# A change to a kernel

A Trainium2 kernel in Tile for eight cores. Each change is traced through the code before it is run; then its result is given, and at the end why.

## The inputs

From the reference program:

~~~python
kernel_name = 'mk_audio_tower_d1_tok_audfeat768_r4_c40f69'
~~~

The reference program's inputs, by name, type and shape, before any split over the cores:

~~~text
x: bfloat16 [64, 256, 192]
L0_tok_Wq: bfloat16 [8, 16]
L0_tok_bq: bfloat16 [8]
L0_tok_Wkv: bfloat16 [16, 16]
L0_tok_bkv: bfloat16 [8]
L0_attn_Wq: bfloat16 [192, 768]
L0_attn_Wk: bfloat16 [192, 192]
L0_attn_Wv: bfloat16 [192, 192]
L0_attn_Wo: bfloat16 [768, 192]
L0_ffn_in_weight: bfloat16 [768, 192]
L0_ffn_in_bias: bfloat16 [768]
L0_ffn_out_weight: bfloat16 [768, 192]
~~~

## The kernel

This version passes the check below.

~~~python
import numpy as np
import ml_dtypes
from concourse import mybir
import concourse.bass as bass
BF = mybir.dt.bfloat16
F32 = mybir.dt.float32
A = mybir.AluOpType
AF = mybir.ActivationFunctionType
X = mybir.AxisListType.X
N_LOC, D, T, HID = 8, 192, 128, 768
NH, NKV, HD = 12, 3, 64
ATTN_SCALE = float((HD * 4 / 12) ** (-0.5))
TOK_SCALE = float(1.0 / np.sqrt(np.float32(D)))
GN = 4
NG = N_LOC // GN
def input_shard_spec():
    return {"x": (("core_a", "core_b", "hbm"), None, None)}
def _tables():
    p = np.arange(128)
    ident = np.eye(128, dtype=np.float32)
    same = (p[:, None] // 8) == (p[None, :] // 8)
    mask = np.where(same, 0.0, -1e30).astype(np.float32)
    bd = ((p[:, None] // 16) == np.arange(8)[None, :]).astype(np.float32)
    inv = 1.0 / (10000.0 ** (np.arange(0, HD, 2, dtype=np.float32) / HD))
    fr = np.outer(np.arange(T, dtype=np.float32), inv.astype(np.float32)).astype(np.float32)
    cos, sin = np.cos(fr), np.sin(fr)
    ck = np.concatenate([cos, cos], 1)
    sk = np.concatenate([sin, -sin], 1)
    cq = np.concatenate([ck, ck], 1).T
    sq = np.concatenate([-sk, -sk], 1).T
    sel = np.zeros((128, 24), np.float32)
    sel[:24] = np.eye(24)
    oh = (p[:, None] % 8 == np.arange(8)[None, :]).astype(np.float32)
    ones = np.ones((128, 1), np.float32)
    parts = [sel, bd, oh, ones, ident, mask, cq, sq, ck, sk]
    offs, o = [], 0
    for a in parts:
        offs.append((o, o + a.shape[1]))
        o += a.shape[1]
    return np.concatenate(parts, 1).astype(ml_dtypes.bfloat16), offs, offs[5][1]
def kernel(tc, ins, outs):
    nc = tc.nc
    V, S, P, PE = nc.vector, nc.scalar, nc.gpsimd, nc.tensor
    x, out = ins["x"], outs[0]
    tab, offs, split = _tables()
    cst = nc.inline_tensor(tab, name="cst_tab")
    from contextlib import ExitStack
    with ExitStack() as es:
        cp = es.enter_context(tc.sbuf_pool(name="const", bufs=1))
        wk = es.enter_context(tc.sbuf_pool(name="work", bufs=2))
        ps = es.enter_context(tc.psum_pool(name="ps", bufs=4))
        pbig = es.enter_context(tc.psum_pool(name="pbig", bufs=2))
        def bank(shape, dt=F32):
            return ps.tile(shape, dt, name="mm", tag="mm")
        wsmall = cp.tile([24, 16], BF, name="wsmall")
        nc.sync.dma_start(out=wsmall[0:8, :], in_=ins["L0_tok_Wq"][:, :])
        nc.scalar.dma_start(out=wsmall[8:24, :], in_=ins["L0_tok_Wkv"][:, :])
        ct = cp.tile([128, split], BF, name="ct")
        nc.sync.dma_start(out=ct[:], in_=cst[:, 0:split])
        xs = cp.tile([128, N_LOC, 2, D], BF, name="xs")
        def load_x(a, b):
            nc.sync.dma_start(out=xs[:, a:b], in_=x[a:b].rearrange("n (h p) d -> p n h d", h=2))
        b_b = cp.tile([128, 2, 8], BF, name="b_b")
        nc.scalar.dma_start(out=b_b[:, 0], in_=ins["L0_tok_bq"][None, :].broadcast_to([128, 8]))
        nc.scalar.dma_start(out=b_b[:, 1], in_=ins["L0_tok_bkv"][None, :].broadcast_to([128, 8]))
        load_x(0, 1)
        load_x(1, 2)
        load_x(2, 4)
        wq = cp.tile([96, 2, HID], BF, name="wq")
        nc.scalar.dma_start(out=wq[:], in_=ins["L0_attn_Wq"][:, :].rearrange("(c p) f -> p c f", c=2))
        wkv = cp.tile([96, 2, 384], BF, name="wkv")
        nc.scalar.dma_start(out=wkv[:, :, 0:192], in_=ins["L0_attn_Wk"][:, :].rearrange("(c p) f -> p c f", c=2))
        nc.scalar.dma_start(out=wkv[:, :, 192:384], in_=ins["L0_attn_Wv"][:, :].rearrange("(c p) f -> p c f", c=2))
        ct2 = cp.tile([128, tab.shape[1] - split], BF, name="ct2")
        nc.scalar.dma_start(out=ct2[:], in_=cst[:, split:])
        load_x(4, 8)
        wo = cp.tile([128, 6, D], BF, name="wo")
        nc.scalar.dma_start(out=wo[:], in_=ins["L0_attn_Wo"][:, :].rearrange("(p c) f -> p c f", p=128))
        win = cp.tile([128, 6, D], BF, name="win")
        nc.scalar.dma_start(out=win[:], in_=ins["L0_ffn_in_weight"][:, :].rearrange("(p c) f -> p c f", p=128))
        wout = cp.tile([128, 6, D], BF, name="wout")
        nc.scalar.dma_start(out=wout[:], in_=ins["L0_ffn_out_weight"][:, :].rearrange("(p c) f -> p c f", p=128))
        binr = cp.tile([128, 6], BF, name="binr")
        nc.scalar.dma_start(out=binr[:], in_=ins["L0_ffn_in_bias"][:].rearrange("(p c) -> p c", p=128))
        sel, bd, oh, ones, ident, mask = [ct[:, a:b] for a, b in offs[:6]]
        cq, sq, ck, sk = [ct2[:, a - split:b - split] for a, b in offs[6:]]
        eps = cp.tile([128, 1], F32, name="eps")
        V.memset(eps[:], 1e-5)
        S.preload_act_table_set("natural_log_exp_and_others")
        bw_ps = bank([128, 24])
        wrep = cp.tile([24, 8, 16], BF, name="wrep")
        V.tensor_copy(wrep[:], wsmall[:, :][:, None, :].broadcast_to([24, 8, 16]))
        PE.matmul(bw_ps[:], lhsT=wrep[:].rearrange("p b t -> p (b t)"), rhs=sel[0:24, :], start=True, stop=True)
        bdqk = cp.tile([128, 2, 64], BF, name="bdqk")
        bdv = cp.tile([128, 64], BF, name="bdv")
        bdm = bd[:, :, None].broadcast_to([128, 8, 8])
        for j, (dst, sc) in enumerate(((bdqk[:, 0], TOK_SCALE), (bdqk[:, 1], 1.0), (bdv[:], 1.0))):
            V.scalar_tensor_tensor(dst.rearrange("p (b s) -> p b s", s=8),
                                   bw_ps[:, j * 8:(j + 1) * 8][:, None, :].broadcast_to([128, 8, 8]),
                                   sc, bdm, A.mult, A.mult)
        bqs = cp.tile([128, 8, 8], F32, name="bqs")
        V.tensor_scalar(bqs[:], b_b[:, 0][:, None, :].broadcast_to([128, 8, 8]), TOK_SCALE, None, A.mult)
        bcf = cp.tile([128, 2], F32, name="bcf")
        bsel = cp.tile([128, 2, 8], F32, name="bsel")
        V.tensor_tensor(bsel[:], b_b[:], oh[:, None, :].broadcast_to([128, 2, 8]), A.mult)
        V.tensor_reduce(bcf[:], bsel[:], X, A.add)
        V.tensor_scalar(bcf[:, 0:1], bcf[:, 0:1], TOK_SCALE, None, A.mult)
        h_all = cp.tile([128, N_LOC, D], BF, name="h_all")
        h2 = cp.tile([128, N_LOC, D], BF, name="h2")
        rcp = cp.tile([128, N_LOC, NH], F32, name="rcp")
        t1 = cp.tile([128, 6, N_LOC, T], BF, name="t1")
        t2 = cp.tile([128, 6, N_LOC, T], BF, name="t2")
        kT = cp.tile([128, N_LOC, 2, NKV, T], BF, name="kT")
        va = cp.tile([128, N_LOC, NKV, 65], BF, name="va")
        V.memset(va[:, :, :, 64:65], 1.0)
        z2T = cp.tile([96, 2, N_LOC, T], BF, name="z2T")
        o_sb = cp.tile([128, N_LOC, D], BF, name="o_sb")
        every = cp.tile([128, 8, N_LOC, D], BF, name="every")
        winT = cp.tile([96, 2, HID], BF, name="winT")
        binT = cp.tile([128, 6], F32, name="binT")
        def layer_norm_T(src, g, dst):
            st = wk.tile([128, GN, 6], F32, name="st")
            mv = wk.tile([128, GN, 2], F32, name="mv")
            rs = wk.tile([128, GN], F32, name="rs")
            z = wk.tile([128, GN, D], BF, name="z")
            for i in range(GN):
                V.bn_stats(st[:, i], src(i))
            for i in range(GN):
                V.bn_aggr(mv[:, i], st[:, i])
            S.activation(rs[:], mv[:, :, 1], AF.Ln, bias=eps[:])
            S.activation(rs[:], rs[:], AF.Exp, scale=-0.5)
            for i in range(GN):
                P.tensor_scalar(z[:, i], src(i), mv[:, i, 0:1], rs[:, i:i + 1], A.subtract, A.mult)
            tp = bank([96, 2, GN, T], BF)
            for i in range(GN):
                for c in range(2):
                    PE.transpose(tp[:, c, i], z[:, i, c * 96:(c + 1) * 96], ident)
            V.tensor_copy(dst, tp[:])
        def stage_a(g):
            L = bank([128, GN, T])
            qkT = []
            q_sb, v_sb = [], []
            for i in range(GN):
                n = g * GN + i
                qk = bank([96, 2, 2, 128])
                for hf in range(2):
                    for c in range(2):
                        PE.matmul(qk[:, c, hf], lhsT=xs[:, n, hf, c * 96:(c + 1) * 96],
                                  rhs=bdqk[:].rearrange("p a b -> p (a b)"), start=True, stop=True)
                qT = wk.tile([96, 2, 128], BF, name="qT", bufs=4)
                kTt = wk.tile([96, 2, 128], BF, name="kTt", bufs=4)
                qk4 = qk[:].rearrange("p c h f -> p (c h) f")
                V.tensor_tensor(qT[:].rearrange("p c (h f) -> p (c h) f", h=2), qk4[:, :, 0:64],
                                bqs[0:96].rearrange("p b s -> p (b s)")[:, None, :].broadcast_to([96, 4, 64]), A.add)
                S.copy(kTt[:].rearrange("p c (h f) -> p (c h) f", h=2), qk4[:, :, 64:128])
                qkT.append((qT, kTt))
                qv = bank([128, 2, D])
                for hf in range(2):
                    PE.matmul(qv[hf * 64:(hf + 1) * 64, 0], lhsT=bdqk[:, 0], rhs=xs[:, n, hf], start=True, stop=True)
                    PE.matmul(qv[hf * 64:(hf + 1) * 64, 1], lhsT=bdv[:], rhs=xs[:, n, hf], start=True, stop=True)
                q = wk.tile([128, D], F32, name="q", bufs=4)
                v = wk.tile([128, D + 1], BF, name="v", bufs=4)
                S.activation(q[:], qv[:, 0], AF.Identity, bias=bcf[:, 0:1])
                S.activation(v[:, 0:D], qv[:, 1], AF.Identity, bias=bcf[:, 1:2])
                V.memset(v[:, D:D + 1], 1.0)
                q_sb.append(q)
                v_sb.append(v)
                PE.matmul(L[:, i], lhsT=ident, rhs=mask, start=True, stop=False)
                for c in range(2):
                    PE.matmul(L[:, i], lhsT=qT[:, c], rhs=kTt[:, c], start=False, stop=c == 1)
            nm = wk.tile([128, GN], BF, name="nm")
            V.tensor_reduce(nm[:], L[:], X, A.max, negate=True)
            LT = bank([128, GN, T])
            for i in range(GN):
                qT, kTt = qkT[i]
                PE.matmul(LT[:, i], lhsT=ident, rhs=mask, start=True, stop=False)
                for c in range(2):
                    PE.matmul(LT[:, i], lhsT=kTt[:, c], rhs=qT[:, c], start=False, stop=False)
                PE.matmul(LT[:, i], lhsT=nm[:, i:i + 1].broadcast_to([128, 128]), rhs=ident, start=False, stop=True)
            pT = wk.tile([128, GN, T], BF, name="pT")
            S.activation(pT[:], LT[:], AF.Exp)
            for j in range(GN // 2):
                av = bank([128, 2, 256])
                rc = wk.tile([128, 2], F32, name="rc")
                for e in range(2):
                    PE.matmul(av[:, e, 0:D + 1], lhsT=pT[:, 2 * j + e], rhs=v_sb[2 * j + e][:], start=True, stop=True)
                V.reciprocal(rc[:], av[:, :, D])
                for e in range(2):
                    V.scalar_tensor_tensor(h_all[:, g * GN + 2 * j + e], av[:, e, 0:D], rc[:, e:e + 1],
                                           q_sb[2 * j + e][:], A.mult, A.add)
        def stage_b(g):
            zT = wk.tile([96, 2, GN, T], BF, name="zT")
            layer_norm_T(lambda i: h_all[:, g * GN + i], g, zT[:])
            gs = slice(g * GN, (g + 1) * GN)
            kb = wk.tile([128, GN, NKV, HD], BF, name="kb")
            for i in range(GN):
                n = g * GN + i
                kv = bank([128, 384])
                for c in range(2):
                    PE.matmul(kv[:], lhsT=zT[:, c, i], rhs=wkv[:, c], start=c == 0, stop=c == 1)
                S.copy(kb[:, i], kv[:, 0:192].rearrange("p (g d) -> p g d", g=NKV))
                S.copy(va[:, n, :, 0:64], kv[:, 192:384].rearrange("p (g d) -> p g d", g=NKV))
            k1 = wk.tile([128, GN * NKV, HD], BF, name="k1")
            k2 = wk.tile([128, GN * NKV, HD], BF, name="k2")
            kr = wk.tile([128, GN * NKV, 160], BF, name="kr")
            kbf = kb[:].rearrange("p n g d -> p (n g) d")
            M = GN * NKV
            V.tensor_tensor(k1[:], kbf, ck[:, None, :].broadcast_to([128, M, HD]), A.mult)
            for a in range(2):
                b = 1 - a
                V.tensor_tensor(k2[:, :, a * 32:(a + 1) * 32], kbf[:, :, b * 32:(b + 1) * 32],
                                sk[:, None, a * 32:(a + 1) * 32].broadcast_to([128, M, 32]), A.mult)
            V.tensor_tensor(kr[:, :, 0:128].rearrange("p m (c d) -> p m c d", c=2),
                            k1[:, :, None, :].broadcast_to([128, M, 2, HD]),
                            k2[:, :, None, :].broadcast_to([128, M, 2, HD]), A.add)
            V.tensor_tensor(kr[:, :, 128:160], k1[:, :, 0:32], k2[:, :, 0:32], A.add)
            for i in range(GN):
                n = g * GN + i
                kp = bank([128, 2, NKV, T], BF)
                for w in range(2):
                    for kvh in range(NKV):
                        PE.transpose(kp[:, w, kvh], kr[:, i * NKV + kvh, w * 32:w * 32 + 128], ident)
                V.tensor_copy(kT[:, n], kp[:])
            qb = wk.tile([128, 6, GN, T], BF, name="qb")
            for c in range(6):
                qp = bank([128, GN, T])
                for cc in range(2):
                    PE.matmul(qp[:], lhsT=wq[:, cc, c * 128:(c + 1) * 128], rhs=zT[:, cc], start=cc == 0, stop=cc == 1)
                S.copy(qb[:, c], qp[:])
                V.tensor_tensor(t1[:, c, gs], qb[:, c], cq[:, None, :].broadcast_to([128, GN, T]), A.mult)
                V.tensor_tensor(t2[:, c, gs], qb[:, c], sq[:, None, :].broadcast_to([128, GN, T]), A.mult)
        tts = (t1, t2)
        def exp_scores(dst, src):
            S.activation(dst, src, AF.Exp, scale=ATTN_SCALE)
        def score_mm(dst, n, kvh, w, last):
            for par in range(2):
                r = slice(par * 64, par * 64 + 64)
                PE.matmul(dst[:, par], lhsT=kT[r, n, w, kvh],
                          rhs=tts[w][r, 2 * kvh:2 * kvh + 2, n], start=w == 0, stop=last)
        def fast_scores(pe_t, units):
            sp = pbig.tile([128, 2, len(units), 2 * T], F32, name="sc", tag="sc")
            for u, (n, kvh) in enumerate(units):
                for w in range(2):
                    score_mm(sp[:, :, u], n, kvh, w, w == 1)
            exp_scores(pe_t[:].rearrange("p a u j k -> p a u (j k)"), sp[:])
        def safe_scores(pe_t, units):
            for u, (n, kvh) in enumerate(units):
                nmh = wk.tile([128, 2, 2], BF, name="nmh")
                mp = pbig.tile([128, 2, 512], F32, name="sc_m", tag="sc")
                for j in range(2):
                    for w in range(2):
                        for par in range(2):
                            r = slice(par * 64, par * 64 + 64)
                            PE.matmul(mp[:, par, j * T:(j + 1) * T], lhsT=tts[w][r, 2 * kvh + j, n],
                                      rhs=kT[r, n, w, kvh], start=w == 0, stop=w == 1)
                V.tensor_reduce(nmh[:], mp[:, :, 0:2 * T].rearrange("p a (j k) -> p a j k", j=2), X, A.max, negate=True)
                sp = pbig.tile([128, 2, 512], F32, name="sc_s", tag="sc")
                for w in range(2):
                    score_mm(sp[:, :, 0:2 * T], n, kvh, w, False)
                for par in range(2):
                    for j in range(2):
                        PE.matmul(sp[:, par, j * T:(j + 1) * T],
                                  lhsT=nmh[:, par, j:j + 1].broadcast_to([128, 128]), rhs=ident,
                                  start=False, stop=j == 1)
                exp_scores(pe_t[:, :, u].rearrange("p a j k -> p a (j k)"), sp[:, :, 0:2 * T])
        def attend(n0, scores):
            units = [(n0 + i, kvh) for i in range(2) for kvh in range(NKV)]
            pts = []
            for a in range(0, 6, 2):
                pe_t = wk.tile([128, 2, 2, 2, T], BF, name="pe_t", bufs=6)
                scores(pe_t, units[a:a + 2])
                pts.append(pe_t)
            for i in range(2):
                n = n0 + i
                osb = wk.tile([128, NH, HD], BF, name="osb")
                for hh in range(2):
                    op = bank([128, 6, 65])
                    for k in range(6):
                        h = hh * 6 + k
                        kvh, j, par = h // 4, (h % 4) // 2, h % 2
                        u = i * NKV + kvh
                        PE.matmul(op[:, k], lhsT=pts[u // 2][:, par, u % 2, j], rhs=va[:, n, kvh], start=True, stop=True)
                    hs = slice(hh * 6, hh * 6 + 6)
                    V.reciprocal(rcp[:, n, hs], op[:, :, 64])
                    V.tensor_tensor(osb[:, hs], op[:, :, 0:64], rcp[:, n, hs][:, :, None].broadcast_to([128, 6, 64]), A.mult)
                otp = bank([128, 6, T], BF)
                of = osb[:].rearrange("p a d -> p (a d)").rearrange("p (m c) -> p c m", c=6)
                for c in range(6):
                    PE.transpose(otp[:, c], of[:, c], ident)
                ot = wk.tile([128, 6, T], BF, name="ot")
                S.copy(ot[:], otp[:])
                wp = bank([128, D])
                for c in range(6):
                    PE.matmul(wp[:], lhsT=ot[:, c], rhs=wo[:, c], start=c == 0, stop=c == 5)
                V.tensor_tensor(h2[:, n], h_all[:, n], wp[:], A.add)
        def out_of_range(g):
            r = rcp[:, g * GN:(g + 1) * GN].rearrange("p n h -> p (n h)")
            ext = wk.tile([128, 2], F32, name="ext")
            bad = wk.tile([128, 1], BF, name="bad")
            V.tensor_reduce(ext[:, 0:1], r, X, A.max)
            V.tensor_reduce(ext[:, 1:2], r, X, A.min)
            V.tensor_scalar(ext[:, 1:2], ext[:, 1:2], 1e-30, None, A.is_lt)
            V.scalar_tensor_tensor(bad[:], ext[:, 0:1], 1e20, ext[:, 1:2], A.is_gt, A.max)
            bp = bank([128, 1])
            PE.matmul(bp[:], lhsT=bad[:].broadcast_to([128, 128]), rhs=ones, start=True, stop=True)
            fl = cp.tile([1, 1], mybir.dt.int32, name=f"fl{g}")
            V.tensor_copy(fl[:], bp[0:1, :])
            return nc.values_load(fl[0:1, 0:1], min_val=0, max_val=128)
        def finish_attention(g):
            layer_norm_T(lambda i: h2[:, g * GN + i], g, z2T[:, :, g * GN:(g + 1) * GN])
        def guard(g, flag):
            with tc.If(flag != 0):
                for i in range(0, GN, 2):
                    attend(g * GN + i, safe_scores)
                finish_attention(g)
        def ffn_prep():
            for half in range(2):
                tp = bank([96, 6, 128], BF)
                for c in range(6):
                    PE.transpose(tp[:, c], win[:, c, half * 96:(half + 1) * 96], ident)
                V.tensor_copy(winT[:, half], tp[:].rearrange("p c f -> p (c f)"))
            V.tensor_copy(binT[:], binr[:])
        def ffn(g):
            gs = slice(g * GN, (g + 1) * GN)
            hs = wk.tile([128, 6, GN, T], BF, name="hs")
            for c in range(6):
                hp = bank([128, GN, T])
                for cc in range(2):
                    PE.matmul(hp[:], lhsT=winT[:, cc, c * 128:(c + 1) * 128], rhs=z2T[:, cc, gs], start=cc == 0, stop=cc == 1)
                S.activation(hs[:, c], hp[:], AF.Gelu, bias=binT[:, c:c + 1])
            for i in range(GN):
                n = g * GN + i
                fp = bank([128, D])
                for c in range(6):
                    PE.matmul(fp[:], lhsT=hs[:, c, i], rhs=wout[:, c], start=c == 0, stop=c == 5)
                V.tensor_tensor(o_sb[:, n], h2[:, n], fp[:], A.add)
        stage_a(0)
        stage_a(1)
        stage_b(0)
        stage_b(1)
        ffn_prep()
        flags = []
        for g in range(NG):
            for i in range(0, GN, 2):
                attend(g * GN + i, fast_scores)
            flags.append(out_of_range(g))
            finish_attention(g)
        for g in range(NG):
            guard(g, flags[g])
            ffn(g)
        with tc.collective(replica_groups=[list(range(8))], shared_outs=[every[:]], sems=1) as cc:
            (recv,) = cc.sems
            cc.remote_dma_broadcast_einops(every[:], o_sb[:], remote_sem=recv, repeat="R p n f -> S p R n f")
            cc.wait_inc(recv, 16, acquire=[every[:]])
        for r in range(8):
            nc.sync.dma_start(out=out[r * 8:(r + 1) * 8].rearrange("n p f -> p n f"), in_=every[:, r])
~~~

## The check

Each version is built for the chip and then run in the instruction-level simulator with its race detector on. The run must end, and the outputs must be finite and agree with the reference within bounds. A version can fail by a data race, a semaphore race, a deadlock, NaN or inf, wrong values, a read of memory that it has not written, or a refusal by the build. The simulator fills memory that was never written with NaN and refuses most reads of bytes that still belong to an earlier tile. Tile gives a tile its slot at its first write; tiles of one tag take their slots in the order in which the code first writes them, while other ready work may be reordered; a deadlock over slots is found when the kernel is built. The race detector takes semaphore waits and drains, with what follows from them, as order. Queue order serves between TensorE's matmuls and transposes, except in the row-tile case below; on another engine it does not order a compute instruction's write after an earlier compute instruction's read, whatever the distance. It also counts as data races, when nothing orders them, two engines on one PSUM bank and 32-partition quadrant, reads included; two matmuls from different row tiles of one tiling mode into one bank and quadrant; and two Pool instructions in which different Q7 cores both read or both write the same 16 partitions, the cores being counted from each operand's start partition. A wait on an engine's compute instruction covers its earlier compute instructions. Most reads of SBUF or PSUM bytes last written under another tensor's name are refused, padding included.

## Change 1, to the kernel above

~~~diff
--- before.py
+++ after.py
@@ -12,7 +12,6 @@
 ATTN_SCALE = float((HD * 4 / 12) ** (-0.5))
 TOK_SCALE = float(1.0 / np.sqrt(np.float32(D)))
 GN = 4
-NG = N_LOC // GN
 def input_shard_spec():
     return {"x": (("core_a", "core_b", "hbm"), None, None)}
 def _tables():
@@ -113,122 +112,122 @@
         kT = cp.tile([128, N_LOC, 2, NKV, T], BF, name="kT")
         va = cp.tile([128, N_LOC, NKV, 65], BF, name="va")
         V.memset(va[:, :, :, 64:65], 1.0)
-        z2T = cp.tile([96, 2, N_LOC, T], BF, name="z2T")
+        z2T = cp.tile([97, 2, N_LOC, T], BF, name="z2T")
         o_sb = cp.tile([128, N_LOC, D], BF, name="o_sb")
         every = cp.tile([128, 8, N_LOC, D], BF, name="every")
-        winT = cp.tile([96, 2, HID], BF, name="winT")
-        binT = cp.tile([128, 6], F32, name="binT")
-        def layer_norm_T(src, g, dst):
-            st = wk.tile([128, GN, 6], F32, name="st")
-            mv = wk.tile([128, GN, 2], F32, name="mv")
-            rs = wk.tile([128, GN], F32, name="rs")
-            z = wk.tile([128, GN, D], BF, name="z")
-            for i in range(GN):
-                V.bn_stats(st[:, i], src(i))
-            for i in range(GN):
-                V.bn_aggr(mv[:, i], st[:, i])
-            S.activation(rs[:], mv[:, :, 1], AF.Ln, bias=eps[:])
+        winT = cp.tile([97, 2, HID], BF, name="winT")
+        mhalf = cp.tile([128, 1], F32, name="mhalf")
+        P.memset(mhalf[:], -0.5)
+        def ln_stats(src):
+            st = wk.tile([128, 6], F32, name="st", bufs=4)
+            mv = wk.tile([128, 2], F32, name="mv", bufs=6)
+            V.bn_stats(st[:], src)
+            V.bn_aggr(mv[:], st[:])
+            return mv
+        def ln_transpose(z, dst, rows=96):
+            tp = bank([96, 2, T], BF)
+            for c in range(2):
+                PE.transpose(tp[:, c], z[:, c * 96:(c + 1) * 96], ident)
+            V.tensor_copy(dst, tp[:])
+        ctx = [dict() for _ in range(N_LOC)]
+        def a1(n):
+            c_ = ctx[n]
+            qk = bank([96, 2, 2, 128])
+            for hf in range(2):
+                for c in range(2):
+                    PE.matmul(qk[:, c, hf], lhsT=xs[:, n, hf, c * 96:(c + 1) * 96],
+                              rhs=bdqk[:].rearrange("p a b -> p (a b)"), start=True, stop=True)
+            qT = wk.tile([96, 2, 128], BF, name="qT", bufs=4)
+            kTt = wk.tile([96, 2, 128], BF, name="kTt", bufs=4)
+            qk4 = qk[:].rearrange("p c h f -> p (c h) f")
+            V.tensor_tensor(qT[:].rearrange("p c (h f) -> p (c h) f", h=2), qk4[:, :, 0:64],
+                            bqs[0:96].rearrange("p b s -> p (b s)")[:, None, :].broadcast_to([96, 4, 64]), A.add)
+            S.copy(kTt[:].rearrange("p c (h f) -> p (c h) f", h=2), qk4[:, :, 64:128])
+            qv = bank([128, 2, D])
+            for hf in range(2):
+                for w, wgt in enumerate((bdqk[:, 0], bdv[:])):
+                    PE.matmul(qv[hf * 64:(hf + 1) * 64, w], lhsT=wgt, rhs=xs[:, n, hf], start=True, stop=True)
+            q = wk.tile([128, D], BF, name="q", bufs=5)
+            v = wk.tile([128, D + 1], BF, name="v", bufs=5)
+            S.activation(q[:], qv[:, 0], AF.Identity, bias=bcf[:, 0:1])
+            S.activation(v[:, 0:D], qv[:, 1], AF.Identity, bias=bcf[:, 1:2])
+            P.memset(v[:, D:D + 1], 1.0)
+            c_.update(qT=qT, kTt=kTt, q=q, v=v)
+        def a2(n):
+            c_ = ctx[n]
+            L = bank([128, T])
+            PE.matmul(L[:], lhsT=ident, rhs=mask, start=True, stop=False)
+            for c in range(2):
+                PE.matmul(L[:], lhsT=c_["qT"][:, c], rhs=c_["kTt"][:, c], start=False, stop=c == 1)
+            nm = wk.tile([128, 1], BF, name="nm", bufs=4)
+            V.tensor_reduce(nm[:], L[:], X, A.max, negate=True)
+            c_.update(nm=nm)
+        def a3(n):
+            c_ = ctx[n]
+            LT = bank([128, T])
+            PE.matmul(LT[:], lhsT=ident, rhs=mask, start=True, stop=False)
+            for c in range(2):
+                PE.matmul(LT[:], lhsT=c_["kTt"][:, c], rhs=c_["qT"][:, c], start=False, stop=False)
+            PE.matmul(LT[:], lhsT=c_["nm"][:].broadcast_to([128, 128]), rhs=ident, start=False, stop=True)
+            pT = wk.tile([128, T], BF, name="pT", bufs=4)
+            S.activation(pT[:], LT[:], AF.Exp)
+            c_.update(pT=pT)
+        def a4(n):
+            c_ = ctx[n]
+            av = bank([128, D + 1])
+            rc = wk.tile([128, 1], F32, name="rc", bufs=4)
+            PE.matmul(av[:], lhsT=c_["pT"][:], rhs=c_["v"][:], start=True, stop=True)
+            V.reciprocal(rc[:], av[:, D:D + 1])
+            V.scalar_tensor_tensor(h_all[:, n], av[:, 0:D], rc[:], c_["q"][:], A.mult, A.add)
+            mv = ln_stats(h_all[:, n])
+            rs = wk.tile([128, 1], F32, name="rs", bufs=4)
+            S.activation(rs[:], mv[:, 1:2], AF.Ln, bias=eps[:])
             S.activation(rs[:], rs[:], AF.Exp, scale=-0.5)
-            for i in range(GN):
-                P.tensor_scalar(z[:, i], src(i), mv[:, i, 0:1], rs[:, i:i + 1], A.subtract, A.mult)
-            tp = bank([96, 2, GN, T], BF)
-            for i in range(GN):
-                for c in range(2):
-                    PE.transpose(tp[:, c, i], z[:, i, c * 96:(c + 1) * 96], ident)
-            V.tensor_copy(dst, tp[:])
-        def stage_a(g):
-            L = bank([128, GN, T])
-            qkT = []
-            q_sb, v_sb = [], []
-            for i in range(GN):
-                n = g * GN + i
-                qk = bank([96, 2, 2, 128])
-                for hf in range(2):
-                    for c in range(2):
-                        PE.matmul(qk[:, c, hf], lhsT=xs[:, n, hf, c * 96:(c + 1) * 96],
-                                  rhs=bdqk[:].rearrange("p a b -> p (a b)"), start=True, stop=True)
-                qT = wk.tile([96, 2, 128], BF, name="qT", bufs=4)
-                kTt = wk.tile([96, 2, 128], BF, name="kTt", bufs=4)
-                qk4 = qk[:].rearrange("p c h f -> p (c h) f")
-                V.tensor_tensor(qT[:].rearrange("p c (h f) -> p (c h) f", h=2), qk4[:, :, 0:64],
-                                bqs[0:96].rearrange("p b s -> p (b s)")[:, None, :].broadcast_to([96, 4, 64]), A.add)
-                S.copy(kTt[:].rearrange("p c (h f) -> p (c h) f", h=2), qk4[:, :, 64:128])
-                qkT.append((qT, kTt))
-                qv = bank([128, 2, D])
-                for hf in range(2):
-                    PE.matmul(qv[hf * 64:(hf + 1) * 64, 0], lhsT=bdqk[:, 0], rhs=xs[:, n, hf], start=True, stop=True)
-                    PE.matmul(qv[hf * 64:(hf + 1) * 64, 1], lhsT=bdv[:], rhs=xs[:, n, hf], start=True, stop=True)
-                q = wk.tile([128, D], F32, name="q", bufs=4)
-                v = wk.tile([128, D + 1], BF, name="v", bufs=4)
-                S.activation(q[:], qv[:, 0], AF.Identity, bias=bcf[:, 0:1])
-                S.activation(v[:, 0:D], qv[:, 1], AF.Identity, bias=bcf[:, 1:2])
-                V.memset(v[:, D:D + 1], 1.0)
-                q_sb.append(q)
-                v_sb.append(v)
-                PE.matmul(L[:, i], lhsT=ident, rhs=mask, start=True, stop=False)
-                for c in range(2):
-                    PE.matmul(L[:, i], lhsT=qT[:, c], rhs=kTt[:, c], start=False, stop=c == 1)
-            nm = wk.tile([128, GN], BF, name="nm")
-            V.tensor_reduce(nm[:], L[:], X, A.max, negate=True)
-            LT = bank([128, GN, T])
-            for i in range(GN):
-                qT, kTt = qkT[i]
-                PE.matmul(LT[:, i], lhsT=ident, rhs=mask, start=True, stop=False)
-                for c in range(2):
-                    PE.matmul(LT[:, i], lhsT=kTt[:, c], rhs=qT[:, c], start=False, stop=False)
-                PE.matmul(LT[:, i], lhsT=nm[:, i:i + 1].broadcast_to([128, 128]), rhs=ident, start=False, stop=True)
-            pT = wk.tile([128, GN, T], BF, name="pT")
-            S.activation(pT[:], LT[:], AF.Exp)
-            for j in range(GN // 2):
-                av = bank([128, 2, 256])
-                rc = wk.tile([128, 2], F32, name="rc")
-                for e in range(2):
-                    PE.matmul(av[:, e, 0:D + 1], lhsT=pT[:, 2 * j + e], rhs=v_sb[2 * j + e][:], start=True, stop=True)
-                V.reciprocal(rc[:], av[:, :, D])
-                for e in range(2):
-                    V.scalar_tensor_tensor(h_all[:, g * GN + 2 * j + e], av[:, e, 0:D], rc[:, e:e + 1],
-                                           q_sb[2 * j + e][:], A.mult, A.add)
-        def stage_b(g):
-            zT = wk.tile([96, 2, GN, T], BF, name="zT")
-            layer_norm_T(lambda i: h_all[:, g * GN + i], g, zT[:])
-            gs = slice(g * GN, (g + 1) * GN)
-            kb = wk.tile([128, GN, NKV, HD], BF, name="kb")
-            for i in range(GN):
-                n = g * GN + i
-                kv = bank([128, 384])
-                for c in range(2):
-                    PE.matmul(kv[:], lhsT=zT[:, c, i], rhs=wkv[:, c], start=c == 0, stop=c == 1)
-                S.copy(kb[:, i], kv[:, 0:192].rearrange("p (g d) -> p g d", g=NKV))
-                S.copy(va[:, n, :, 0:64], kv[:, 192:384].rearrange("p (g d) -> p g d", g=NKV))
-            k1 = wk.tile([128, GN * NKV, HD], BF, name="k1")
-            k2 = wk.tile([128, GN * NKV, HD], BF, name="k2")
-            kr = wk.tile([128, GN * NKV, 160], BF, name="kr")
-            kbf = kb[:].rearrange("p n g d -> p (n g) d")
-            M = GN * NKV
-            V.tensor_tensor(k1[:], kbf, ck[:, None, :].broadcast_to([128, M, HD]), A.mult)
+            z = wk.tile([128, D], BF, name="z", bufs=4)
+            P.tensor_scalar(z[:], h_all[:, n], mv[:, 0:1], rs[:], A.subtract, A.mult)
+            c_.update(z=z)
+        def a5(n):
+            c_ = ctx[n]
+            zT = wk.tile([96, 2, T], BF, name="zT", bufs=4)
+            ln_transpose(c_["z"], zT[:])
+            c_.update(zT=zT)
+        def b1(n):
+            c_ = ctx[n]
+            zT = c_["zT"]
+            kv = bank([128, 384])
+            for c in range(2):
+                PE.matmul(kv[:], lhsT=zT[:, c], rhs=wkv[:, c], start=c == 0, stop=c == 1)
+            kb = wk.tile([128, NKV, HD], BF, name="kb", bufs=3)
+            S.copy(kb[:], kv[:, 0:192].rearrange("p (g d) -> p g d", g=NKV))
+            S.copy(va[:, n, :, 0:64], kv[:, 192:384].rearrange("p (g d) -> p g d", g=NKV))
+            qp = pbig.tile([128, 6, T], F32, name="qp", tag="sc")
+            for c in range(6):
+                for cc in range(2):
+                    PE.matmul(qp[:, c], lhsT=wq[:, cc, c * 128:(c + 1) * 128], rhs=zT[:, cc], start=cc == 0, stop=cc == 1)
+            qb = wk.tile([128, 6, T], BF, name="qb", bufs=3)
+            S.copy(qb[:], qp[:])
+            k1 = wk.tile([128, NKV, HD], BF, name="k1", bufs=3)
+            k2 = wk.tile([128, NKV, HD], BF, name="k2", bufs=3)
+            kr = wk.tile([128, NKV, 160], BF, name="kr", bufs=3)
+            P.tensor_tensor(k1[:], kb[:], ck[:, None, :].broadcast_to([128, NKV, HD]), A.mult)
             for a in range(2):
                 b = 1 - a
-                V.tensor_tensor(k2[:, :, a * 32:(a + 1) * 32], kbf[:, :, b * 32:(b + 1) * 32],
-                                sk[:, None, a * 32:(a + 1) * 32].broadcast_to([128, M, 32]), A.mult)
+                P.tensor_tensor(k2[:, :, a * 32:(a + 1) * 32], kb[:, :, b * 32:(b + 1) * 32],
+                                sk[:, None, a * 32:(a + 1) * 32].broadcast_to([128, NKV, 32]), A.mult)
             V.tensor_tensor(kr[:, :, 0:128].rearrange("p m (c d) -> p m c d", c=2),
-                            k1[:, :, None, :].broadcast_to([128, M, 2, HD]),
-                            k2[:, :, None, :].broadcast_to([128, M, 2, HD]), A.add)
+                            k1[:, :, None, :].broadcast_to([128, NKV, 2, HD]),
+                            k2[:, :, None, :].broadcast_to([128, NKV, 2, HD]), A.add)
             V.tensor_tensor(kr[:, :, 128:160], k1[:, :, 0:32], k2[:, :, 0:32], A.add)
-            for i in range(GN):
-                n = g * GN + i
-                kp = bank([128, 2, NKV, T], BF)
-                for w in range(2):
-                    for kvh in range(NKV):
-                        PE.transpose(kp[:, w, kvh], kr[:, i * NKV + kvh, w * 32:w * 32 + 128], ident)
-                V.tensor_copy(kT[:, n], kp[:])
-            qb = wk.tile([128, 6, GN, T], BF, name="qb")
-            for c in range(6):
-                qp = bank([128, GN, T])
-                for cc in range(2):
-                    PE.matmul(qp[:], lhsT=wq[:, cc, c * 128:(c + 1) * 128], rhs=zT[:, cc], start=cc == 0, stop=cc == 1)
-                S.copy(qb[:, c], qp[:])
-                V.tensor_tensor(t1[:, c, gs], qb[:, c], cq[:, None, :].broadcast_to([128, GN, T]), A.mult)
-                V.tensor_tensor(t2[:, c, gs], qb[:, c], sq[:, None, :].broadcast_to([128, GN, T]), A.mult)
+            V.tensor_tensor(t1[:, :, n], qb[:], cq[:, None, :].broadcast_to([128, 6, T]), A.mult)
+            (P if n % 2 else V).tensor_tensor(t2[:, :, n], qb[:], sq[:, None, :].broadcast_to([128, 6, T]), A.mult)
+            c_.update(kr=kr)
+        def b2(n):
+            kr = ctx[n]["kr"]
+            kp = bank([128, 2, NKV, T], BF)
+            for w in range(2):
+                for kvh in range(NKV):
+                    PE.transpose(kp[:, w, kvh], kr[:, kvh, w * 32:w * 32 + 128], ident)
+            V.tensor_copy(kT[:, n], kp[:])
         tts = (t1, t2)
         def exp_scores(dst, src):
             S.activation(dst, src, AF.Exp, scale=ATTN_SCALE)
@@ -263,36 +262,56 @@
                                   lhsT=nmh[:, par, j:j + 1].broadcast_to([128, 128]), rhs=ident,
                                   start=False, stop=j == 1)
                 exp_scores(pe_t[:, :, u].rearrange("p a j k -> p a (j k)"), sp[:, :, 0:2 * T])
-        def attend(n0, scores):
-            units = [(n0 + i, kvh) for i in range(2) for kvh in range(NKV)]
-            pts = []
-            for a in range(0, 6, 2):
-                pe_t = wk.tile([128, 2, 2, 2, T], BF, name="pe_t", bufs=6)
-                scores(pe_t, units[a:a + 2])
-                pts.append(pe_t)
-            for i in range(2):
-                n = n0 + i
-                osb = wk.tile([128, NH, HD], BF, name="osb")
-                for hh in range(2):
-                    op = bank([128, 6, 65])
-                    for k in range(6):
-                        h = hh * 6 + k
-                        kvh, j, par = h // 4, (h % 4) // 2, h % 2
-                        u = i * NKV + kvh
-                        PE.matmul(op[:, k], lhsT=pts[u // 2][:, par, u % 2, j], rhs=va[:, n, kvh], start=True, stop=True)
-                    hs = slice(hh * 6, hh * 6 + 6)
-                    V.reciprocal(rcp[:, n, hs], op[:, :, 64])
-                    V.tensor_tensor(osb[:, hs], op[:, :, 0:64], rcp[:, n, hs][:, :, None].broadcast_to([128, 6, 64]), A.mult)
-                otp = bank([128, 6, T], BF)
-                of = osb[:].rearrange("p a d -> p (a d)").rearrange("p (m c) -> p c m", c=6)
-                for c in range(6):
-                    PE.transpose(otp[:, c], of[:, c], ident)
-                ot = wk.tile([128, 6, T], BF, name="ot")
-                S.copy(ot[:], otp[:])
-                wp = bank([128, D])
-                for c in range(6):
-                    PE.matmul(wp[:], lhsT=ot[:, c], rhs=wo[:, c], start=c == 0, stop=c == 5)
-                V.tensor_tensor(h2[:, n], h_all[:, n], wp[:], A.add)
+        UNITS = [(n, kvh) for n in range(N_LOC) for kvh in range(NKV)]
+        def c1(tiles, scores, keep):
+            for a in tiles:
+                pe_t = wk.tile([128, 2, 2, 2, T], BF, name="pe_t", bufs=5)
+                scores(pe_t, UNITS[2 * a:2 * a + 2])
+                keep[a] = pe_t
+        def c2(n, pts):
+            osb = wk.tile([128, NH, HD], BF, name="osb", bufs=3)
+            for hh in range(2):
+                op = bank([128, 6, 65])
+                for k in range(6):
+                    h = hh * 6 + k
+                    kvh, j, par = h // 4, (h % 4) // 2, h % 2
+                    u = n * NKV + kvh
+                    PE.matmul(op[:, k], lhsT=pts[u // 2][:, par, u % 2, j], rhs=va[:, n, kvh], start=True, stop=True)
+                hs = slice(hh * 6, hh * 6 + 6)
+                V.reciprocal(rcp[:, n, hs], op[:, :, 64])
+                V.tensor_tensor(osb[:, hs], op[:, :, 0:64], rcp[:, n, hs][:, :, None].broadcast_to([128, 6, 64]), A.mult)
+            ctx[n].update(osb=osb)
+        def c3(n):
+            otp = bank([128, 6, T], BF)
+            of = ctx[n]["osb"][:].rearrange("p a d -> p (a d)").rearrange("p (m c) -> p c m", c=6)
+            for c in range(6):
+                PE.transpose(otp[:, c], of[:, c], ident)
+            ot = wk.tile([128, 6, T], BF, name="ot", bufs=3)
+            S.copy(ot[:], otp[:])
+            ctx[n].update(ot=ot)
+        def c4(n):
+            ot = ctx[n]["ot"]
+            wp = bank([128, D])
+            for c in range(6):
+                PE.matmul(wp[:], lhsT=ot[:, c], rhs=wo[:, c], start=c == 0, stop=c == 5)
+            V.tensor_tensor(h2[:, n], h_all[:, n], wp[:], A.add)
+            mv = ln_stats(h2[:, n])
+            rs = wk.tile([128, 1], F32, name="rs2", bufs=4)
+            P.tensor_scalar(rs[:], mv[:, 1:2], 1e-5, None, A.add)
+            P.tensor_tensor(rs[:], rs[:], mhalf[:], A.pow)
+            z = wk.tile([128, D], BF, name="z2", bufs=4)
+            P.tensor_scalar(z[:], h2[:, n], mv[:, 0:1], rs[:], A.subtract, A.mult)
+            ctx[n].update(z2=z)
+        def c5(n):
+            ln_transpose(ctx[n]["z2"], z2T[0:96, :, n])
+        def safe_attention(ns):
+            keep = {}
+            c1(sorted({(n * NKV + k) // 2 for n in ns for k in range(NKV)}), safe_scores, keep)
+            for n in ns:
+                c2(n, keep)
+                c3(n)
+                c4(n)
+                c5(n)
         def out_of_range(g):
             r = rcp[:, g * GN:(g + 1) * GN].rearrange("p n h -> p (n h)")
             ext = wk.tile([128, 2], F32, name="ext")
@@ -306,51 +325,73 @@
             fl = cp.tile([1, 1], mybir.dt.int32, name=f"fl{g}")
             V.tensor_copy(fl[:], bp[0:1, :])
             return nc.values_load(fl[0:1, 0:1], min_val=0, max_val=128)
-        def finish_attention(g):
-            layer_norm_T(lambda i: h2[:, g * GN + i], g, z2T[:, :, g * GN:(g + 1) * GN])
-        def guard(g, flag):
-            with tc.If(flag != 0):
-                for i in range(0, GN, 2):
-                    attend(g * GN + i, safe_scores)
-                finish_attention(g)
         def ffn_prep():
             for half in range(2):
                 tp = bank([96, 6, 128], BF)
                 for c in range(6):
                     PE.transpose(tp[:, c], win[:, c, half * 96:(half + 1) * 96], ident)
-                V.tensor_copy(winT[:, half], tp[:].rearrange("p c f -> p (c f)"))
-            V.tensor_copy(binT[:], binr[:])
-        def ffn(g):
-            gs = slice(g * GN, (g + 1) * GN)
-            hs = wk.tile([128, 6, GN, T], BF, name="hs")
-            for c in range(6):
-                hp = bank([128, GN, T])
-                for cc in range(2):
-                    PE.matmul(hp[:], lhsT=winT[:, cc, c * 128:(c + 1) * 128], rhs=z2T[:, cc, gs], start=cc == 0, stop=cc == 1)
-                S.activation(hs[:, c], hp[:], AF.Gelu, bias=binT[:, c:c + 1])
-            for i in range(GN):
-                n = g * GN + i
+                V.tensor_copy(winT[0:96, half], tp[:].rearrange("p c f -> p (c f)"))
+            bp = bank([6, 128], BF)
+            PE.transpose(bp[:], binr[:], ident)
+            brow = cp.tile([6, 128], BF, name="brow")
+            V.tensor_copy(brow[:], bp[:])
+            nc.sync.dma_start(out=winT[96:97, 0].rearrange("p (c f) -> p c f", c=6), in_=brow[:])
+            P.memset(winT[96:97, 1], 0.0)
+            P.memset(z2T[96:97], 1.0)
+        def f1(n0):
+            ns = slice(n0, n0 + 2)
+            hs = wk.tile([128, 6, 2, T], BF, name="hs", bufs=2)
+            for c0, cn in ((0, 4), (4, 2)):
+                hp = pbig.tile([128, cn, 2 * T], F32, name="hp", tag="sc")
+                for k in range(cn):
+                    c = c0 + k
+                    for cc in range(2):
+                        PE.matmul(hp[:, k], lhsT=winT[:, cc, c * 128:(c + 1) * 128], rhs=z2T[:, cc, ns],
+                                  start=cc == 0, stop=cc == 1)
+                S.activation(hs[:, c0:c0 + cn].rearrange("p c n t -> p c (n t)"), hp[:], AF.Gelu)
+            ctx[n0].update(hs=hs)
+        def f2(n0):
+            hs = ctx[n0]["hs"]
+            for i in range(2):
+                n = n0 + i
                 fp = bank([128, D])
                 for c in range(6):
                     PE.matmul(fp[:], lhsT=hs[:, c, i], rhs=wout[:, c], start=c == 0, stop=c == 5)
                 V.tensor_tensor(o_sb[:, n], h2[:, n], fp[:], A.add)
-        stage_a(0)
-        stage_a(1)
-        stage_b(0)
-        stage_b(1)
-        ffn_prep()
-        flags = []
-        for g in range(NG):
-            for i in range(0, GN, 2):
-                attend(g * GN + i, fast_scores)
-            flags.append(out_of_range(g))
-            finish_attention(g)
-        for g in range(NG):
-            guard(g, flags[g])
-            ffn(g)
-        with tc.collective(replica_groups=[list(range(8))], shared_outs=[every[:]], sems=1) as cc:
-            (recv,) = cc.sems
-            cc.remote_dma_broadcast_einops(every[:], o_sb[:], remote_sem=recv, repeat="R p n f -> S p R n f")
-            cc.wait_inc(recv, 16, acquire=[every[:]])
-        for r in range(8):
-            nc.sync.dma_start(out=out[r * 8:(r + 1) * 8].rearrange("n p f -> p n f"), in_=every[:, r])
+        def send(n0, n1):
+            with tc.collective(replica_groups=[list(range(8))], shared_outs=[every[:, :, n0:n1]], sems=1) as cc:
+                (recv,) = cc.sems
+                cc.remote_dma_broadcast_einops(every[:, :, n0:n1], o_sb[:, n0:n1], remote_sem=recv,
+                                               repeat="R p n f -> S p R n f")
+                cc.wait_inc(recv, 16, acquire=[every[:, :, n0:n1]])
+            ov = out[:, :, :].rearrange("(r n) p f -> p r n f", r=8)
+            for r in range(8):
+                nc.sync.dma_start(out=ov[:, r, n0:n1], in_=every[:, r, n0:n1])
+        def run(stages, ticks, offset=0):
+            for t in ticks:
+                for lag, fn in stages:
+                    n = t - lag
+                    if 0 <= n < N_LOC:
+                        fn(n)
+        engines = {mybir.EngineType.PE}
+        pts, flags = {}, {}
+        def sc(n):
+            c1(([n // 2 * 3, n // 2 * 3 + 1] if n % 2 == 0 else [n // 2 * 3 + 2]), fast_scores, pts)
+        def avn(n):
+            c2(n, pts)
+            if n % GN == GN - 1:
+                flags[n // GN] = out_of_range(n // GN)
+        stages = [(4, c5), (3, c4), (2, c3), (1, avn), (0, sc)]
+        with tc.manual_schedule(engines=engines):
+            run([(6, b2), (5, b1), (4, a5), (3, a4), (2, a3), (1, a2), (0, a1)], range(N_LOC + 6))
+            ffn_prep()
+            run(stages, range(N_LOC + 4))
+        for g in range(2):
+            with tc.If(flags[g] != 0):
+                safe_attention(range(g * GN, g * GN + GN))
+            f1(4 * g)
+            f2(4 * g)
+            send(4 * g, 4 * g + 2)
+            f1(4 * g + 2)
+            f2(4 * g + 2)
+            send(4 * g + 2, 4 * g + 4)
~~~

### Trace

1. Hunks in order.
- `NG` is removed.
- `z2T` and `winT` grow to 97 partitions, `binT` goes, and `mhalf` is new. Stages A and B split into per-sample `a1`..`a5`, `b1`, `b2` with new `bufs`. `q` becomes BF16, `qp` moves to `pbig` tag "sc", and `k1`, `k2` and odd `t2` move to Pool.
- `attend` and `finish_attention` split into `c1`..`c5`. `pe_t` goes from 6 bufs to 5. `c4` forms `rs2` on Pool with `A.pow`. `safe_attention(ns)` is new.
- `ffn_prep` puts the bias into `winT[96:97, 0]` through a transpose and a DMA, with two Pool memsets. `f1`, `f2` and `send` are new, there are four collectives, and the order is set by `run` under `tc.manual_schedule` for PE.

2. Leftover names. `NG` appeared only in the removed driver lines. `binT` appeared only in the removed `ffn_prep` line and in `ffn`. `out_of_range` still uses `GN`, which remains.

3. Slots in the first `run`, deepest stage first in each tick. `q` and `v` are written in `a1(n)` at tick n and read in `a4(n)` at tick n+3. At tick 3 `a4(0)` precedes `a1(3)`, so samples 1, 2, 3 are live: 3 of 5 slots. `qT` and `kTt` are read last in `a3` at n+2, 2 live of 4. `nm`, `pT`, `z`, `zT` and `kr` each live one tick, with 3 or 4 bufs. In the last tick, 13, only `b2(7)` runs. Each "mm" tile is consumed inside its own stage function, so a slot waits only on work written earlier. No cycle forms here.

4. New PSUM shapes. `qp` is 6×128×4 = 3072 B, under the 4096 B of `sp` (2×2×256×4), so tag "sc" stays at 2 banks × 2, and with 4 "mm" banks the total is 8. Each `qp[:, c]` is 512 B: c = 0..3 lie in the first bank, c = 4, 5 in the second. Groups run one after another (`start=cc == 0, stop=cc == 1`), so a later start clears bits of finished groups only, and their data stays. `hp` with cn = 4 is 4096 B, each `hp[:, k]` 1024 B at offsets 0, 1024, 2048, 3072, none crossing a bank. `av` is 193×4 = 772 B. The `qv` matmuls are the same four in the same order, each a single group.

5. `pe_t` on the fast path, 5 slots. `sc(0)` writes tiles 0, 1; `sc(1)` writes 2; `sc(2)` writes 3, 4; `sc(3)` writes 5. `c2(n)` reads `u // 2` for u = 3n..3n+2: n=0 reads 0, 1; n=1 reads 1, 2; n=2 reads 3, 4; n=7 reads 10, 11. At tick 1 `avn(0)` frees tile 0 and `sc(1)` writes 2. At tick 2 `avn(1)` frees 1, 2 before `sc(2)` writes 3, 4. At most two are live, and every tile is written a tick or more before its reader.

6. `pe_t` on the safe path. `safe_attention(range(0, 4))` calls `c1(sorted({(n * NKV + k) // 2 ...}), safe_scores, keep)`. With u = 0..11 the set is {0,1,2,3,4,5}, six tiles; for g = 1, u = 12..23 gives {6..11}, six again. All six come from `wk.tile(..., name="pe_t", bufs=5)` and are written in the code before the first `c2`. The old `attend` held three tiles in six slots. Does six in five close a cycle?
- Tile 5 gets its slot at its first write, the `exp_scores` of unit (3,1). It needs tile 0 released.
- Tile 0 is released after `c2(0)` reads `pts[0]`, in the matmuls into `op`, tag "mm".
- `c2(0)` needs tiles 0 and 1, `va` and a free "mm" slot. `safe_scores` uses only "sc", `nmh` and `pe_t`. So nothing `c2(0)` needs waits on tile 5, and no tag has a first write that must follow tile 5's.
- The `with tc.If` lines sit outside `tc.manual_schedule`, so ready work may be reordered. The exp of unit (3,1) waits while holding one "sc" slot; unit (3,2) takes the other for `sc_m`, which frees it after its `V.tensor_reduce`, and `sc_s` can take it. `c2(0)` is ready, runs, frees tile 0, and the exp proceeds.
The count exceeds the slots by one, but the tag order alone does not force a deadlock. Likely it would arise only if PE kept program order inside the `If`, which the printed lines do not ask for.

7. Bias row, values. `binr[p, c]` is bias[6p + c], and `win[p, c]` is row 6p + c. `winT[d, half, c*128 + p]` comes from `win[p, c]`. `brow[c, p]` equals `binr[p, c]`, and it is meant for column c×128 + p of row 96, which matches. With `z2T[96]` = 1, cc = 0 adds the bias and cc = 1 adds `winT[96, 1]` = 0. The transpose output is [6, 128] BF16, even length and word aligned. Rows 0..95 of `z2T` are written by `c5` for every n, row 96 by the memset, all before `f1`.

8. Bias row, the DMA. `out=winT[96:97, 0].rearrange("p (c f) -> p c f", c=6)` has shape [1, 6, 128], while `in_=brow[:]` has shape [6, 128]. Both hold 768 elements, and each side takes its partitions from dim 0, so neither steps partitions in a later dim, the form that the Trainium skill's page "DMA: Bandwidth & Descriptors" says mis-addresses. The ranks differ, three against two. The passing code matches shapes on both sides of every `dma_start`, broadcasting `[None, :]` to reach [128, 8]. The lines of `dma_start` that compare shapes are not printed. This is an open risk of refusal.

9. Pool instructions. The two memsets on partition 96 write different tiles, and each starts at a quadrant start. All other Pool operands span partitions 0..127 from partition 0, so core k meets the same 16 partitions in every one. None touches PSUM: `kb`, `qb`, `mv`, `h2` and `h_all` are SBUF. Is `A.pow` in a Pool `tensor_tensor` legal? The Trainium skill does not say; operands `rs` and `mhalf` are both [128, 1] F32, and (var + 1e-5)^-0.5 is the right value. `mhalf` is set before use. The two memsets counted from start partition 96 are core 0 by the check's count.

10. The matmul with 97 contraction rows starts at partition 0 on both operands and stays within 128 rows.

11. `send`. Each collective has its own `recv` and a disjoint slice `every[:, :, n0:n1]`, with `wait_inc(recv, 16)` as before for one broadcast. `ov[:, r, n]` is `out[8r + n]`, the old mapping. The sends cover 0:2, 2:4, 4:6, 6:8. The slice is strided: 768 B runs at a step of 3072 B per rank. A `tc.If` now follows two collectives, and how semaphores are handed out across four collectives is not printed.

12. SBUF shrinks, since the work tiles lose their `GN` dimension. `q` in BF16 adds one rounding before an `h_all` that is BF16 already.

13. Weighing. The data flow, slot counts on the fast path and index maps hold. Three points stand against the version: the DMA whose two sides differ in rank (step 8), Pool `pow` (step 9), and six `pe_t` tiles in five slots (step 6). The first is a mismatch visible in the printed shapes and is met while the kernel is traced, before any scheduling. The slot excess comes later and resolves by reordering. The forecast is a refusal by the build, at the `brow` DMA most probably, with a pass as the next likeliest outcome.

Verdict before the run: the build refuses it (chance of passing: 30 in 100).

### Result

The version passed the check.

## Why change 1 passed

A near version deadlocked:

~~~text
concourse.bass_interp.DeadlockException: Deadlock detected!
Tile pe_t_1357 (needed by I-1356, BassTileConditionalBlock from kernel.py::390) is waiting for a slot of tag 'pe_t' (without tag= or offset=, a tile's tag is its name) of pool 'work' (bufs=5); only 2 of that tag's slots are held (by pe_t_1285, pe_t_1345), but this control-flow block can't start until as many are free as its body uses.
If the tiles on a line above must be live at the same time, raise bufs= for their tag or give some of them another tag.
Core 0, ins I-1813, InstMatmult from kernel.py::349 deadlocked waiting for instruction I-1712, InstTensorCopy from kernel.py::131 to complete in instruction I-1813
[cut]
~~~

From that version to this one:

~~~diff
--- before.py
+++ after.py
@@ -375,33 +375,23 @@
                         fn(n)
         engines = {mybir.EngineType.PE}
+        pts, flags = {}, {}
+        def sc(n):
+            c1(([n // 2 * 3, n // 2 * 3 + 1] if n % 2 == 0 else [n // 2 * 3 + 2]), fast_scores, pts)
+        def avn(n):
+            c2(n, pts)
+            if n % GN == GN - 1:
+                flags[n // GN] = out_of_range(n // GN)
+        stages = [(4, c5), (3, c4), (2, c3), (1, avn), (0, sc)]
         with tc.manual_schedule(engines=engines):
             run([(6, b2), (5, b1), (4, a5), (3, a4), (2, a3), (1, a2), (0, a1)], range(N_LOC + 6))
             ffn_prep()
-            pts = {}
-            def sc(n):
-                c1(([n // 2 * 3, n // 2 * 3 + 1] if n % 2 == 0 else [n // 2 * 3 + 2]), fast_scores, pts)
-            flags = {}
-            def avn(n):
-                c2(n, pts)
-                if n % GN == GN - 1:
-                    flags[n // GN] = out_of_range(n // GN)
-            stages = [(4, c5), (3, c4), (2, c3), (1, avn), (0, sc)]
-            run(stages, range(8))
-            with tc.If(flags[0] != 0):
-                safe_attention(range(0, 4))
-            f1(0)
-            f1(2)
-            f2(0)
-            f2(2)
-            send(0, 4)
-            run(stages, range(8, N_LOC + 4))
-            f1(4)
-            f2(4)
-            with tc.If(flags[1] != 0):
-                safe_attention(range(4, 8))
-                f1(4)
-                f2(4)
-            send(4, 6)
-            f1(6)
-            f2(6)
-            send(6, 8)
+            run(stages, range(N_LOC + 4))
+        for g in range(2):
+            with tc.If(flags[g] != 0):
+                safe_attention(range(g * GN, g * GN + GN))
+            f1(4 * g)
+            f2(4 * g)
+            send(4 * g, 4 * g + 2)
+            f1(4 * g + 2)
+            f2(4 * g + 2)
+            send(4 * g + 2, 4 * g + 4)
~~~

The tightest place is tag `pe_t`, with `bufs=5`, at the entry of `tc.If`. The rule comes from the message: a control-flow block cannot start until as many slots of the tag are free as its body uses.

In the near version the first `If` follows `run(stages, range(8))`. `sc(6)` has written tiles 9 and 10, and `sc(7)` has written tile 11. At tick 7 `avn(6)` reads 9 and 10. Tiles 10 and 11 are read last by `avn(7)` (u = 21..23) at tick 8, which comes after the `If`. No other fast-path tile has a reader after the `If`, so two tiles are held, the count that the message gives (pe_t_1285 and pe_t_1345). Three slots are free. By the message that is fewer than the body uses (`safe_attention` creates six tiles; the number of slots it asks for is not printed), so pe_t_1357 waits for ever. Tile finds a slot deadlock while building, so no program results.

Here `run(stages, range(N_LOC + 4))` runs ticks 0..11 before any `If`. All twelve fast-path tiles have their last reader ahead of the block, and `f1`, `f2` and `send` create no `pe_t`. All five slots can be free at entry. The diff also moves both `If` blocks out of `tc.manual_schedule`; the message reports a wait at the entry of the block, not inside its body, and the runs shown do not test that move alone. Inside the block, `c2(0)` needs only tiles 0 and 1 and releases tile 0, so the sixth tile can get a slot.

No printed run shows the safe arm being taken. The simulator pass does not settle the `brow` DMA or Pool `A.pow` on the chip (not run).

The trace in hindsight. Step 13 went wrong: "a mismatch visible in the printed shapes and is met while the kernel is traced". It assumed that `dma_start` refuses sides of different rank, although step 8 had said those lines are not printed. The printed code showed 768 elements on each side, partitions taken from dim 0 on both, and by step 7 a matching order. No printed rule was broken, so a pass was the better forecast. The build accepted both this DMA and Pool `A.pow`.

Step 6 reached the right result for this version but is wrong where it says a deadlock "would arise only if PE kept program order inside the `If`". Tiles held across the entry of the `If` cause one, as in the near version. No step counted the `pe_t` tiles live at that point. Step 5's table, extended to `avn(7)` at tick 8 of `range(N_LOC + 4)`, gives none. The six tiles in five slots stand in the passing version and are no fault there. The remaining counts hold.

To carry over. When a `tc.If` is placed in or after a software-pipelined loop and shares a pool tag with it, list that tag's tiles that are written before the block and read last after it, and compare the free slots with what the body uses. A difference in rank between the two sides of a DMA with equal element count and order was not refused here.
